# Pool queue for the last batch: row sends issued in pairs with completion waits, and the second mini tile's scatter moved between the two choices

A Trainium2 kernel in raw Bass, reviewed for correctness before it was run.

## The reference

~~~python
import numpy as np
import jax
import jax.numpy as jnp
def _softmax(x, axis=-1):
    return jax.nn.softmax(x, axis=axis)
def _gelu(x):
    return jax.nn.gelu(x, approximate=True)
def _silu(x):
    return jax.nn.silu(x)
def _sigmoid(x):
    return jax.nn.sigmoid(x)
def _layernorm(x, axis=-1, eps=1e-05):
    m = jnp.mean(x, axis=axis, keepdims=True)
    v = jnp.var(x, axis=axis, keepdims=True)
    return (x - m) / jnp.sqrt(v + eps)
def _scatter_add(tgt, idx, src, axis=0):
    return tgt.at[idx].add(src)
def _segment_sum(src, seg, n):
    return jax.ops.segment_sum(src, seg, n)
kernel_name = 'mk_xattn_ffn_d1_seqx_r4_8e2e26'
def setup_inputs(seed: int=0):
    np.random.seed(seed)
    _w = jnp.asarray
    def _rec_inputs():
        import jax
        import jax.numpy as jnp
        _rk = jax.random.key(seed)
        x = -0.0003929 + 0.9999 * jax.random.normal(jax.random.fold_in(_rk, 1), (4, 512, 256), jnp.float32)
        _lenS = 512 - jax.random.randint(jax.random.fold_in(_rk, 7), (4,), 0, max(1, 512 // 4) + 1, jnp.int32)
        _lenS2 = 512 - jax.random.randint(jax.random.fold_in(_rk, 8), (4,), 0, max(1, 512 // 4) + 1, jnp.int32)
        _ctx_768P = jax.random.normal(jax.random.fold_in(_rk, 11), (4, 16, 192), jnp.float32)
        _ctx_768c = jax.random.dirichlet(jax.random.fold_in(_rk, 511), 0.3 * jnp.ones((16,), jnp.float32), (4, 512))
        _ctx_768t = jnp.einsum('bsk,bkd->bsd', _ctx_768c, _ctx_768P)
        _ctx_768t = _ctx_768t * jax.lax.rsqrt(jnp.mean(jnp.square(_ctx_768t)) + 1e-12) * 0.953939
        ctx_768 = -7.36909e-05 + 0.999899 * (_ctx_768t + 0.3 * jax.random.normal(jax.random.fold_in(_rk, 611), (4, 512, 192), jnp.float32))
        return (x, ctx_768)
    x, ctx_768 = _rec_inputs()
    def _L0_xattn_setup():
        import jax, jax.numpy as jnp
        import numpy as np
        IMG_DIM, TXT_DIM, HID = (256, 192, 256)
        B, LQ, LK = (8, 512, 512)
        key = jax.random.key(seed)
        ks = jax.random.split(key, 8)
        s_img = 1.0 / np.sqrt(IMG_DIM)
        s_txt = 1.0 / np.sqrt(TXT_DIM)
        return {'image_features': jax.random.normal(ks[0], (B, LQ, IMG_DIM), jnp.float32), 'text_features': jax.random.normal(ks[1], (B, LK, TXT_DIM), jnp.float32), 'Wq': jax.random.uniform(ks[2], (IMG_DIM, HID), jnp.float32, -s_img, s_img), 'bq': jax.random.uniform(ks[3], (HID,), jnp.float32, -s_img, s_img), 'Wk': jax.random.uniform(ks[4], (TXT_DIM, HID), jnp.float32, -s_txt, s_txt), 'bk': jax.random.uniform(ks[5], (HID,), jnp.float32, -s_txt, s_txt), 'Wv': jax.random.uniform(ks[6], (TXT_DIM, HID), jnp.float32, -s_txt, s_txt), 'bv': jax.random.uniform(ks[7], (HID,), jnp.float32, -s_txt, s_txt)}
    _L0_xattn_all = _L0_xattn_setup()
    _L0_xattn_in = {k: v for k, v in _L0_xattn_all.items() if k in ('Wq', 'bq', 'Wk', 'bk', 'Wv', 'bv')}
    del _L0_xattn_all
    def _L0_ffn_setup():
        import jax, jax.numpy as jnp
        import numpy as np
        B, S, H, M, E, K = (4, 512, 256, 1024, 8, 2)
        key = jax.random.key(seed)
        ks = jax.random.split(key, 6)
        x = jax.random.normal(ks[0], (B, S, H), dtype=jnp.float32)
        Wr = jax.random.normal(ks[1], (E, H), dtype=jnp.float32) * (1.0 / np.sqrt(H))
        W1 = jax.random.normal(ks[2], (E, M, H), dtype=jnp.float32) * np.sqrt(2.0 / (H + M))
        b1 = jax.random.normal(ks[3], (E, M), dtype=jnp.float32) * 1e-06
        W2 = jax.random.normal(ks[4], (E, H, M), dtype=jnp.float32) * np.sqrt(2.0 / (H + M))
        b2 = jax.random.normal(ks[5], (E, H), dtype=jnp.float32) * 1e-06
        return {'x': x, 'Wr': Wr, 'W1': W1, 'b1': b1, 'W2': W2, 'b2': b2}
    _L0_ffn_all = _L0_ffn_setup()
    _L0_ffn_in = {k: v for k, v in _L0_ffn_all.items() if k in ('Wr', 'W1', 'b1', 'W2', 'b2')}
    del _L0_ffn_all
    return {'x': x, 'ctx_768': ctx_768, 'L0_xattn_Wq': _L0_xattn_in['Wq'], 'L0_xattn_bq': _L0_xattn_in['bq'], 'L0_xattn_Wk': _L0_xattn_in['Wk'], 'L0_xattn_bk': _L0_xattn_in['bk'], 'L0_xattn_Wv': _L0_xattn_in['Wv'], 'L0_xattn_bv': _L0_xattn_in['bv'], 'L0_ffn_Wr': _L0_ffn_in['Wr'], 'L0_ffn_W1': _L0_ffn_in['W1'], 'L0_ffn_b1': _L0_ffn_in['b1'], 'L0_ffn_W2': _L0_ffn_in['W2'], 'L0_ffn_b2': _L0_ffn_in['b2']}
def reference(x, ctx_768, L0_xattn_Wq, L0_xattn_bq, L0_xattn_Wk, L0_xattn_bk, L0_xattn_Wv, L0_xattn_bv, L0_ffn_Wr, L0_ffn_W1, L0_ffn_b1, L0_ffn_W2, L0_ffn_b2):
    import jax
    import jax.numpy as jnp
    def _L0_xattn_ref(image_features, text_features, Wq, bq, Wk, bk, Wv, bv):
        import jax, jax.numpy as jnp
        import numpy as np
        IMG_DIM, TXT_DIM, HID = (256, 192, 256)
        B, LQ, LK = (8, 512, 512)
        query = jnp.einsum('bqi,ih->bqh', image_features, Wq) + bq
        key = jnp.einsum('bkt,th->bkh', text_features, Wk) + bk
        value = jnp.einsum('bkt,th->bkh', text_features, Wv) + bv
        scale = 1.0 / jnp.sqrt(jnp.asarray(HID, query.dtype))
        scores = jnp.einsum('bqh,bkh->bqk', query, key) * scale
        weights = jax.nn.softmax(scores, axis=-1)
        attended = jnp.einsum('bqk,bkh->bqh', weights, value)
        return attended
    def _L0_ffn_ref(x, Wr, W1, b1, W2, b2):
        import jax, jax.numpy as jnp
        import numpy as np
        B, S, H, M, E, K = (4, 512, 256, 1024, 8, 2)
        logits = jnp.einsum('bsh,eh->bse', x, Wr)
        probs = jax.nn.softmax(logits, axis=-1)
        top_v, top_i = jax.lax.top_k(probs, K)
        top_v = top_v / jnp.sum(top_v, axis=-1, keepdims=True)
        out = jnp.zeros_like(x)
        for e in range(E):
            w_e = jnp.sum(jnp.where(top_i == e, top_v, 0.0), axis=-1)
            h = jnp.einsum('bsh,mh->bsm', x, W1[e]) + b1[e]
            h = jax.nn.gelu(h, approximate=False)
            y = jnp.einsum('bsm,hm->bsh', h, W2[e]) + b2[e]
            out = out + y * w_e[..., None]
        return out
    x = x + _L0_xattn_ref(_layernorm(x, axis=-1), ctx_768, L0_xattn_Wq, L0_xattn_bq, L0_xattn_Wk, L0_xattn_bk, L0_xattn_Wv, L0_xattn_bv)
    x = x + _L0_ffn_ref(_layernorm(x, axis=-1), L0_ffn_Wr, L0_ffn_W1, L0_ffn_b1, L0_ffn_W2, L0_ffn_b2)
    return x
_drawn_inputs = setup_inputs
def setup_inputs(seed=0):
    import zlib
    import numpy as np
    out = dict(_drawn_inputs(seed))
    spreads = {}
    factors = {'L0_xattn_bq': 4.631, 'L0_xattn_bk': 8.0, 'L0_ffn_b1': 8.0, 'L0_ffn_b2': 8.0}
    for name, (base, spread) in spreads.items():
        noise = np.random.default_rng([zlib.crc32(name.encode()), seed]).standard_normal(out[name].shape)
        drawn = base * np.exp(spread * noise) if base else spread * noise
        out[name] = jnp.asarray(drawn.astype(out[name].dtype))
    for name, factor in factors.items():
        out[name] = (out[name] * factor).astype(out[name].dtype)
    return out
~~~

## The kernel before

This version passed the check below.

Parts that the change does not touch are left out, as marked.

~~~python
import math
from contextlib import ExitStack
import concourse.bass as bass
from concourse import mybir
F32 = mybir.dt.float32
F16 = mybir.dt.float16
BF16 = mybir.dt.bfloat16
I32 = mybir.dt.int32
ALU = mybir.AluOpType
ACT = mybir.ActivationFunctionType
AX = mybir.AxisListType
P = 128
B, LQ, D = 4, 512, 256
LK, TXT = 512, 192
E, M = 8, 1024
EPS = 1e-5
LEAST = -3e38
SCALE = float(D) ** -0.5
QT = LQ // P
KT = LK // P
NT = B * QT
DC = D // P
MC = M // P
TXT2 = TXT - P
FEAT = TXT + 1
PART = [P, FEAT - P]
N = NT * P
META = 4
ROW = D + META
TR = 2 * P
REGION = TR + N
UNITS = 2 * E
RING = 4
STAGE = list(range(RING + 1)) + [(u - RING - 1) % RING for u in range(RING + 1, UNITS)]
XBUF = 3
WARM2 = 5
WARM3 = 6
MQ = MC // 4
FIRST_E = E - 1
MINI = -(-((B - 2) * LQ - FIRST_E * (P - 1)) // P)
EARLY = -(-(2 * (B - 1) * LQ - MINI * P - E * (TR - 1)) // TR)
BLOCKS = (2 * N - MINI * P - EARLY * TR + E * (P - 1)) // P
SINGLES = E - 1
PAIRS = (BLOCKS - SINGLES) // 2
LATE = PAIRS + SINGLES
SLOTS = EARLY + LATE + MINI
FIRST_LATE = MINI + EARLY
SEG = 2 * E
XB = 2
MB = 4
WARM = 14
# ... lines 52 to 57 left out
TILES = expert_tiles()
NTILES = len(TILES)
LAST = NTILES - 1
# ... lines 61 to 70 left out
BEFORE = [sum(halves(k) for k in range(t)) for t in range(NTILES + 1)]
GROUPS = [sum(groups(k) for k in range(t)) for t in range(NTILES + 1)]
# ... lines 73 to 90 left out
def build(nc, x, ctxT, WqT, bq, WkT, WvB, WrT, W1T, b1, W2T, b2, rows, out):
    uses = projection_order()
    with ExitStack() as ctx:
        def psum(name, shape, dt=F32):
            return ctx.enter_context(nc.psum_tensor(name, shape, dt))
        def sem(name):
            return ctx.enter_context(nc.semaphore(name))
        def sb(name, shape, dt=F32, scope=ctx):
            return scope.enter_context(nc.sbuf_tensor(name, shape, dt))
# ... lines 100 to 244 left out
        o_full = sem("o_full")
        x2_ready = sem("x2_ready")
        gap_ready = sem("gap_ready")
        ratio_ready = sem("ratio_ready")
        row_split = sem("row_split")
        pads_set = sem("pads_set")
        chosen_ready = sem("chosen_ready")
        gate_ready = sem("gate_ready")
        sent = [sem(f"sent{i}") for i in range(2)]
        staged_in = [sem(f"staged_in{i}") for i in range(RING + 1)]
        squared = sem("squared")
        scale_ready = sem("scale_ready")
        down_ready = sem("down_ready")
        high_ready = sem("high_ready")
        low_ready = sem("low_ready")
        chain = sem("chain")
        tables_ready = sem("tables_ready")
        spare_set = sem("spare_set")
        stored = sem("stored")
        added = sem("added")
        xt_in = [sem(f"xt_in{i}") for i in range(XB)]
        meta_in = [sem(f"meta_in{i}") for i in range(MB)]
        h_full = sem("h_full")
        g_ready = sem("g_ready")
        gs_ready = sem("gs_ready")
        y_full = sem("y_full")
        y_ready = sem("y_ready")
        g_high = sem("g_high")
        y_biased = sem("y_biased")
        gated = sem("gated")
        warmed = sem("warmed")
        def bank_of(*use):
            return proj[uses[use] % 2]
        def unit_tiles(u):
            e = u // 2
            return (w1h[:, e, :], w1l[:, e, :]) if u % 2 == 0 else (w2h[:, e, :], w2l[:, e, :])
        def rows_in(t):
            return 16 * (t // XB + 1)
        def metas_in(t):
            return 16 * (t // MB + 1)
        def split_of(t, m):
            return GROUPS[t] + m // chunks(t) + 1
        block = ctx.enter_context(nc.Block())
        @block.sync
        def _(sp):
            def load_unit(u):
                earlier = [k for k in range(u) if STAGE[k] == STAGE[u]]
                if earlier:
                    sp.wait_ge(low_ready, earlier[-1] + 1)
                src = W1T[u // 2] if u % 2 == 0 else W2T[u // 2]
                c = DC if u % 2 == 0 else MC
                sp.dma_start(stages[STAGE[u]].rearrange("p (c n) -> p c n", c=c),
                             src.rearrange("(c p) n -> p c n", p=P)).then_inc(staged_in[STAGE[u]], 16)
            def load_ctx(b):
                if b >= 2:
                    sp.wait_ge(s_full, QT * (b - 1))
                sp.dma_start(ctx_sb[b % 2][:, 0, :], ctxT[b, 0:P, :]).then_inc(ctx_in[b % 2], 16)
                sp.dma_start(ctx_sb[b % 2][0:TXT2, 1, :], ctxT[b, P:TXT, :]).then_inc(ctx_in[b % 2], 16)
            def load_x(b):
                if b >= XBUF:
                    sp.wait_ge(xn2_ready, b - XBUF + 1)
                    sp.wait_ge(stored, 16 * (b - XBUF + 1))
                sp.dma_start(x_sb[b % XBUF], x[b].rearrange("(t p) d -> p t d", p=P)).then_inc(x_in[b % XBUF], 16)
            load_x(0)
            sp.dma_start(wqT_sb[:, :, 0:D], WqT.rearrange("(c p) n -> p c n", p=P)).then_inc(wqk_in, 16)
            sp.dma_start(wkT_sb[:, :, 0:FEAT], WkT.rearrange("(c p) n -> p c n", p=P)).then_inc(wqk_in, 16)
            load_ctx(0)
            sp.dma_start(wv_sb[:, 0, :], WvB[0:P, :]).then_inc(wv_in, 16)
            sp.dma_start(wv_sb[0:FEAT - P, 1, :], WvB[P:FEAT, :]).then_inc(wv_in, 16)
            load_unit(0)
            load_unit(1)
            load_x(1)
            sp.dma_start(wr_sb[:], WrT.rearrange("(c p) n -> p c n", p=P)).then_inc(wr_in, 16)
            load_unit(2)
            load_unit(3)
            load_ctx(1)
            load_unit(4)
            sp.wait_ge(proj_full, uses["qb", 0, 0] + 1)
            load_x(2)
            for u in range(5, UNITS):
                load_unit(u)
                if u == 6:
                    load_ctx(2)
                if u == 8:
                    load_x(3)
                if u == 10:
                    load_ctx(3)
            def load_rows(t):
                if t >= XB:
                    sp.wait_ge(h_full, GROUPS[t - XB + 1])
                if t >= MB:
                    sp.wait_ge(added, 16 * BEFORE[t - MB + 1])
                slot, wide = TILES[t], width(t)
                first = sp.value_load(row_of[0:1, slot:slot + 1], min_val=0, max_val=E * REGION - wide)
                sp.dma_start_transpose(xT[:, t % XB, :, 0:wide],
                                       rows[bass.ds(first, wide), 0:D].bitcast(F16)).then_inc(xt_in[t % XB], 16)
                sp.dma_start(xm[:, t % MB, 0:halves(t), :],
                             rows[bass.ds(first, wide), D:ROW].rearrange("(h p) d -> p h d", p=P)).then_inc(meta_in[t % MB], 16)
            sp.wait_ge(tables_ready, 1)
            sp.wait_ge(pads_set, 16 * E)
            for i in range(2):
                sp.wait_ge(sent[i], 16 * QT * 2)
            sp.wait_ge(s_full, QT * B)
            load_rows(0)
            load_rows(1)
            sp.wait_ge(low_ready, UNITS - 1)
            sp.dma_start(b2_sb[:], b2.partition_broadcast(P)).then_inc(b2_in, 16)
            sp.wait_ge(tables_ready, 2)
            sp.wait_ge(sent[0], 16 * QT * 4)
            for t in range(MINI, FIRST_LATE):
                load_rows(t)
            sp.wait_ge(tables_ready, 3)
            for i in range(2):
                sp.wait_ge(sent[i], 16 * QT * 4)
            for t in range(FIRST_LATE, NTILES):
                load_rows(t)
            sp.wait_ge(spare_set, 16)
            sp.wait_ge(stored, 16 * B)
            sp.wait_ge(added, 16 * BEFORE[NTILES])
        @block.gpsimd
        def _(pool):
            nc.gpsimd.memset(busy[:], 1.0).then_inc(busy_set, 1)
            nc.gpsimd.memset(ident[:], 0.0).then_inc(prep, 1)
            nc.gpsimd.memset(ones[:], 1.0).then_inc(prep, 1)
            nc.gpsimd.memset(send[0][:], 0.0).then_inc(prep, 1)
            nc.gpsimd.memset(ones32[:], 1.0)
            nc.gpsimd.memset(half[:], -0.5)
            nc.gpsimd.memset(euler[:], math.e)
            nc.gpsimd.memset(none[:], 0.0)
            nc.gpsimd.memset(again[:], 0.0)
            nc.gpsimd.memset(sq[:], 0.0)
            nc.gpsimd.memset(warm[:], 0.0)
            nc.gpsimd.memset(slot_min[:, PAIRS:LATE], float(PAIRS))
            nc.gpsimd.memset(slot_wide[:, 0:PAIRS], float(TR))
            nc.gpsimd.memset(slot_wide[:, PAIRS:LATE], float(P))
            exact = dict(allow_small_or_imprecise_dtypes=True)
            nc.gpsimd.iota(spare[:], pattern=[[P, 2]], base=N, channel_multiplier=1).then_inc(prep, 1)
            pool.wait_ge(prep, 4)
            nc.gpsimd.tensor_copy(send[0][:, 0:2, ROW - 1:ROW].bitcast(I32),
                                  spare[:].unsqueeze(2)).then_inc(prep, 1)
            nc.gpsimd.affine_select(out=ident[:], in_=ident[:], compare_op=ALU.not_equal, fill=1.0, base=0,
                                    pattern=[[-1, P]], channel_multiplier=1)
            nc.gpsimd.affine_select(out=before[:], in_=ones[:], compare_op=ALU.is_gt, fill=0.0, base=0,
                                    pattern=[[1, P]], channel_multiplier=-1)
            nc.gpsimd.iota(rank8[:], pattern=[[0, QT], [-1, E]], base=E, channel_multiplier=0, **exact)
            nc.gpsimd.iota(token[:], pattern=[[P, NT]], base=0, channel_multiplier=1)
            nc.gpsimd.iota(slot_no[:], pattern=[[1, EARLY]], base=0, channel_multiplier=0, **exact)
            nc.gpsimd.iota(slot_row[:], pattern=[[TR, EARLY]], base=0, channel_multiplier=0, **exact)
            nc.gpsimd.iota(slot_min[:, 0:PAIRS], pattern=[[1, PAIRS]], base=0, channel_multiplier=0, **exact)
            nc.gpsimd.iota(slot_add[:], pattern=[[1, LATE]], base=0, channel_multiplier=0, **exact)
            nc.gpsimd.iota(expert_no[:], pattern=[[1, E]], base=0, channel_multiplier=0, **exact)
            nc.gpsimd.iota(seg_no[:], pattern=[[1, SEG]], base=0, channel_multiplier=0, **exact)
            nc.gpsimd.iota(lane[:], pattern=[[P, 2]], base=0, channel_multiplier=1, **exact)
            nc.gpsimd.iota(base[:], pattern=[[REGION, E]], base=TR, channel_multiplier=0, **exact).then_inc(consts, 1)
            pool.wait_ge(consts, 1)
            def rsqrt(which, b, var, done):
                pool.wait_ge(var, b + 1)
                nc.gpsimd.tensor_tensor(rstd[:, which, b * QT:(b + 1) * QT], vare[:, which, b * QT:(b + 1) * QT],
                                        half[:, b * QT:(b + 1) * QT], ALU.pow).then_inc(done, 1)
            def second_over_first(b):
                pool.wait_ge(gap_ready, b + 1)
                nc.gpsimd.tensor_tensor(ratio[:], euler[:], gap[:], ALU.pow).then_inc(ratio_ready, 1)
            def send_rows(b, k, tiles=range(QT)):
                pool.wait_ge(gate_ready, b + 1)
                pool.wait_ge(row_split, 2 * (b + 1))
                for q in tiles:
                    pool.indirect_dma_start(out=rows, out_offset=bass.IndirectOffsetOnAxis(ap=place[:, b, k, q:q + 1], axis=0),
                                            in_=send[b % 2][:, q, :], in_offset=None).then_inc(sent[b % 2], 16)
            rsqrt(0, 0, ln_var, ln_rstd)
            for b in range(B):
                last = b == B - 1
                if not last:
                    rsqrt(0, b + 1, ln_var, ln_rstd)
                if not b:
                    pool.wait_ge(prep, 5)
                    for e in range(E):
                        pool.dma_start(rows[e * REGION:e * REGION + TR, :].rearrange("(h p) d -> p h d", p=P),
                                       send[0][:, 0:2, :]).then_inc(pads_set, 16)
                    pool.dma_start(out[N:N + TR, :].rearrange("(h p) d -> p h d", p=P),
                                   send[0][:, 0:2, 0:D]).then_inc(spare_set, 16)
                if b:
                    second_over_first(b - 1)
                    send_rows(b - 1, 0)
                if not last:
                    rsqrt(1, b, ln2_var, ln2_rstd)
                if b:
                    send_rows(b - 1, 1)
            rsqrt(1, B - 1, ln2_var, ln2_rstd)
            def scatter(t):
                for r in range(halves(t)):
                    pool.wait_ge(y_ready, BEFORE[t] + r + 1)
                    if r == 0:
                        pool.wait_ge(added, 16 * (BEFORE[t] + r))
                    pool.indirect_dma_start(out=out, out_offset=bass.IndirectOffsetOnAxis(
                                                ap=xm[:, t % MB, r, META - 1:META].bitcast(I32), axis=0),
                                            in_=y2[:, t % 2, r, :], in_offset=None, compute_op=ALU.add).then_inc(added, 16)
            second_over_first(B - 1)
            pool.wait_ge(stored, 16 * (B - 1))
            pool.wait_ge(spare_set, 16)
            scatter(0)
            send_rows(B - 1, 0)
            send_rows(B - 1, 1)
            for t in range(1, FIRST_LATE):
                scatter(t)
            pool.wait_ge(stored, 16 * B)
            for t in range(FIRST_LATE, NTILES):
                scatter(t)
        @block.tensor
        def _(pe):
            pe.wait_ge(busy_set, 1)
            for k in range(WARM):
                nc.tensor.matmul(o_ps[0][:], busy[:, 0:P], busy[:], start=True, stop=True)
            def begin(use):
                n = uses[use]
                if n >= 2:
                    pe.wait_ge(proj_free[n % 2], n // 2)
                return proj[n % 2]
            def taken(use):
                pe.wait_ge(proj_free[uses[use] % 2], uses[use] // 2 + 1)
            def fold():
                pe.wait_ge(wqk_in, 32)
                for c in range(DC):
                    bank = begin(("a", 0, c))
                    for k in range(DC):
                        i = nc.tensor.matmul(bank[:, 0:FEAT], wqT_sb[:, k, c * P:(c + 1) * P], wkT_sb[:, k, 0:FEAT],
                                             start=(k == 0), stop=(k == DC - 1))
                    i.then_inc(proj_full, 1)
                pe.wait_ge(b_in, 32)
                bank = begin(("qb", 0, 0))
                for c in range(2):
                    for k in range(DC):
                        i = nc.tensor.matmul(bank[0:PART[c], c:c + 1], wkT_sb[:, k, c * P:c * P + PART[c]], bq_sb[:, k:k + 1],
                                             start=(k == 0), stop=(k == DC - 1))
                i.then_inc(proj_full, 1)
            def values(b, chunks=range(KT)):
                if b == 0:
                    pe.wait_ge(wv_in, 32)
                    pe.wait_ge(ones_row, 2)
                pe.wait_ge(ctx_in[b % 2], 32 * (b // 2 + 1))
                for k in chunks:
                    bank = begin(("v", b, k))
                    for t in range(2):
                        i = nc.tensor.matmul(bank[:, 0:D], ctx_sb[b % 2][0:PART[t], t, k * P:(k + 1) * P],
                                             wv_sb[0:PART[t], t, :], start=(t == 0), stop=(t == 1))
                    i.then_inc(proj_full, 1)
            def turn_rows(name, b, src):
                for c in range(DC):
                    bank = begin((name, b, c))
                    for q in range(QT):
                        i = nc.tensor.transpose(bank[:, q * P:(q + 1) * P], src[:, q, c * P:(c + 1) * P], ident[:])
                    i.then_inc(proj_full, 1)
            def turn_x(b):
                if b == 0:
                    pe.wait_ge(consts, 1)
                pe.wait_ge(xn_ready, b + 1)
                turn_rows("xt", b, xn)
            def queries(b):
                if b == 0:
                    pe.wait_ge(qb_ready, 1)
                taken(("xt", b, 0))
                taken(("xt", b, 1))
                for c in range(2):
                    bank = begin(("q", b, c))
                    for t in range(DC):
                        i = nc.tensor.matmul(bank[0:PART[c], 0:LQ], a_sb[:, t, c * P:c * P + PART[c]], normT[:, t, :],
                                             start=(t == 0), stop=(t == DC - 1))
                    i.then_inc(proj_full, 1)
            def scores(b, q):
                n = QT * b + q
                if q == 0:
                    taken(("q", b, 0))
                    taken(("q", b, 1))
                if n >= 2:
                    pe.wait_ge(p_ready, n - 1)
                for c in range(DC):
                    i = nc.tensor.matmul(s_ps[n % 2][:, 0:LK], qT[0:PART[c], c, q * P:(q + 1) * P], ctx_sb[b % 2][0:PART[c], c, :],
                                         start=(c == 0), stop=(c == DC - 1))
                i.then_inc(s_full, 1)
            def turn_probs(b, q):
                n = QT * b + q
                pe.wait_ge(p_ready, n + 1)
                if n >= 2:
                    pe.wait_ge(pt_ready, n - 1)
                for k in range(KT):
                    i = nc.tensor.transpose(t_ps[n % 2][:, k * P:(k + 1) * P], probs[:, n % 2, k * P:(k + 1) * P], ident[:])
                i.then_inc(t_full, 1)
            def attend(b, q):
                n = QT * b + q
                pe.wait_ge(pt_ready, n + 1)
                if n >= 2:
                    pe.wait_ge(x2_ready, n - 1)
                for k in range(KT):
                    i = nc.tensor.matmul(o_ps[n % 2][:, 0:D], probsT[:, n % 2, k, :], v_sb[:, k, :],
                                         start=(k == 0), stop=(k == KT - 1))
                i.then_inc(o_full, 1)
            def turn_normal(b):
                pe.wait_ge(xn2_ready, b + 1)
                turn_rows("x2t", b, xn2)
            def logits(b):
                pe.wait_ge(wr_in, 16)
                bank = begin(("logits", b, 0))
                taken(("x2t", b, 0))
                taken(("x2t", b, 1))
                for q in range(QT):
                    for c in range(DC):
                        i = nc.tensor.matmul(bank[:, q * E:(q + 1) * E], normT[:, c, q * P:(q + 1) * P],
                                             wr_sb[:, c, :], start=(c == 0), stop=(c == DC - 1))
                i.then_inc(proj_full, 1)
            def ranks(b):
                bank = begin(("rank", b, 0))
                pe.wait_ge(chosen_ready, b + 1)
                m = chosen[:].rearrange("p q e -> p (q e)")
                n = QT * E
                nc.tensor.matmul(bank[:, 0:n], before[:], m, start=True, stop=False, skip_group_check=True)
                for k in range(1, QT):
                    nc.tensor.matmul(bank[:, k * E:n], ones[:], m[:, 0:n - k * E], start=False, stop=False,
                                     skip_group_check=True)
                for k in range(QT):
                    i = nc.tensor.matmul(bank[:, n:n + E], ones[:], m[:, k * E:(k + 1) * E], start=False,
                                         stop=(k == QT - 1), skip_group_check=True)
                i.then_inc(proj_full, 1)
            def add_all(e):
                if e == 0:
                    pe.wait_ge(b1q_ready, 1)
                pe.wait_ge(squared, 2 * (e + 1))
                bank = begin(("sum", e, 0))
                if e == 0:
                    nc.tensor.matmul(bank[:, 2:2 + UNITS], ones32[:], sq[:, :, 1], start=True, stop=True)
                nc.tensor.matmul(bank[:, 0:2], ones32[:], sq[:, 2 * e:2 * e + 2, 0],
                                 start=True, stop=True).then_inc(proj_full, 1)
            def keep_warm(n, bank=o_ps[0]):
                for k in range(n):
                    nc.tensor.matmul(bank[:], busy[:, 0:P], busy[:], start=True, stop=True)
            b = 0
            fold()
            values(0, range(0, 1))
            turn_x(0)
            values(0, range(1, 3))
            queries(0)
            values(0, range(3, 4))
            scores(b, 0)
            add_all(0)
            scores(b, 1)
            scores(b, 2)
            turn_probs(b, 0)
            scores(b, 3)
            turn_probs(b, 1)
            attend(b, 0)
            attend(b, 1)
            turn_x(b + 1)
            turn_probs(b, 2)
            turn_probs(b, 3)
            queries(b + 1)
            add_all(1)
            attend(b, 2)
            attend(b, 3)
            values(b + 1, range(0, 2))
            values(b + 1, range(2, 4))
            for b in range(1, B - 1):
                scores(b, 0)
                scores(b, 1)
                turn_normal(b - 1)
                turn_probs(b, 0)
                add_all(2 * b)
                scores(b, 2)
                logits(b - 1)
                attend(b, 0)
                turn_probs(b, 1)
                turn_probs(b, 2)
                scores(b, 3)
                turn_x(b + 1)
                attend(b, 1)
                queries(b + 1)
                turn_probs(b, 3)
                attend(b, 2)
                ranks(b - 1)
                add_all(2 * b + 1)
                attend(b, 3)
                values(b + 1, range(0, 2))
                values(b + 1, range(2, 4))
            def hidden(t, e, piece):
                m, part = piece // 2, piece % 2
                if piece == 0:
                    pe.wait_ge(xt_in[t % XB], rows_in(t))
                group = GROUPS[t] + m // chunks(t)
                if m % chunks(t) == 0 and part == 0 and group >= 4:
                    pe.wait_ge(g_ready, group - 3)
                to = (m % chunks(t)) * width(t)
                for k in range(part * 3, part * 3 + 3):
                    w, x_at = ((w1h, 0), (w1h, DC), (w1l, 0))[k // DC]
                    c = k % DC
                    at = c * M + m * P
                    i = nc.tensor.matmul(h_ps[group % 4][:, to:to + width(t)],
                                         w[:, bass.ds(e, 1), at:at + P].rearrange("p a n -> p (a n)"),
                                         xT[:, t % XB, x_at + c, 0:width(t)],
                                         start=(k == 0), stop=(k == 3 * DC - 1))
                if m % chunks(t) == chunks(t) - 1 and part == 1:
                    i.then_inc(h_full, 1)
            def second(t, e, r, m):
                n = BEFORE[t] + r
                if m == 0 and n >= 2:
                    pe.wait_ge(y_biased, n - 1)
                if r == 0 and m % chunks(t) == 0:
# ... lines 648 to 713 left out
            for t in range(MINI, LAST - 1):
                if t + 1 == FIRST_LATE:
                    pe.wait_ge(tables_ready, 3)
                then = expert(t + 1)
# ... lines 718 to 735 left out
        def _(act):
# ... lines 737 to 908 left out
            for t in range(MINI, NTILES):
                if t == FIRST_LATE:
                    act.wait_ge(tables_ready, 3)
                e = expert(t)
# ... lines 913 to 915 left out
        def _(dve):
# ... lines 917 to 983 left out
            def rows_high(b):
                dve.wait_ge(xn2_ready, b + 1)
                if b >= 2:
                    dve.wait_ge(sent[b % 2], 32 * QT * (b // 2))
                if b == 0:
                    dve.wait_ge(pads_set, 16 * E)
# ... lines 990 to 1551 left out
            for t in range(MINI, LAST - 1):
                if t > MINI:
                    result(t - 1, halves(t - 1) - 1, before)
                if t + 1 == FIRST_LATE:
                    dve.wait_ge(tables_ready, 3)
                then = expert(t + 1)
# ... lines 1558 to 1578 left out
def kernel(x, ctx_768, L0_xattn_Wq, L0_xattn_bq, L0_xattn_Wk, L0_xattn_bk, L0_xattn_Wv, L0_xattn_bv,
# ... lines 1580 to 1600 left out
    args = [nc.dram_tensor(n, a.shape, mybir.dt.from_np(a.dtype), kind="ExternalInput").ap() for n, a in arrays.items()]
    out = nc.dram_tensor("out", (N + TR, D), F32, kind="ExternalOutput").ap()
    rows = nc.dram_tensor("rows", (E * REGION, ROW), F32).ap()
# ... lines 1604 to 1607 left out
~~~

## The change

The last batch's token rows used to go out as eight back-to-back indirect DMAs, with every scatter after the first queued behind them. The change issues them two at a time and waits for each pair to land before starting the next, so that few row sends are in flight at once. Once the first choice's rows are out, the second mini tile's result is scattered into `out` before the second choice's rows are sent. The remaining early tiles follow in the old order.

~~~diff
--- before.py
+++ after.py
@@ -441,11 +441,17 @@
             second_over_first(B - 1)
             pool.wait_ge(stored, 16 * (B - 1))
             pool.wait_ge(spare_set, 16)
             scatter(0)
-            send_rows(B - 1, 0)
-            send_rows(B - 1, 1)
-            for t in range(1, FIRST_LATE):
+            for k in range(2):
+                for q in range(0, QT, 2):
+                    if k or q:
+                        landed = QT * B + QT * k + q
+                        pool.wait_ge(sent[(B - 1) % 2], 16 * landed)
+                    send_rows(B - 1, k, range(q, q + 2))
+                if k == 0:
+                    scatter(1)
+            for t in range(2, FIRST_LATE):
                 scatter(t)
             pool.wait_ge(stored, 16 * B)
             for t in range(FIRST_LATE, NTILES):
                 scatter(t)
~~~

## The check

The check is the build for the chip, then a run in the instruction-level simulator with its race detector on. The run must end, and the outputs must be finite and agree with the reference within bounds. The ways it can end:

A. it passes
B. a data race: two accesses to the same memory (SBUF, PSUM or DRAM) that nothing orders, a PSUM bank conflict among them
C. a semaphore race: a wait that different increments can meet, or an increment or clear that is not ordered with a wait and can change what the wait sees
D. deadlock or hang: instructions wait on each other for ever, whether the build finds the cycle, the simulator stops, or the run times out
E. NaN or inf turns up in an output or on the way
F. wrong values: finite, but they differ from the reference by more than the check allows
G. a read of memory that was never written or still holds another tile's data, or an access out of bounds
H. the build refuses the kernel: no space, an operand or instruction that the hardware rules do not allow, or a check of the builder such as low-precision accumulation
I. the chip stops the program with an error

## The review, before the run

Only the Pool stream changes, between `scatter(0)` and the loop over early tiles. The objects involved are `sent[1]`, `added`, `y_ready`, `send[1]`, `rows` and `out`.

**Counts on `sent[1]` (least trusted).** The new wait is `pool.wait_ge(sent[(B - 1) % 2], 16 * landed)` with `landed = QT * B + QT * k + q`.
- With B = 4 the semaphore is `sent[1]`. The only visible increments come from `send_rows`, 16 for each tile `q`.
- Batches 1 and 3 use `sent[1]`. Batch 1 sends QT = 4 tiles for each of two choices, which is 8 DMAs and a value of 128.
- Three unchanged lines confirm this unit. SP waits for `16 * QT * 2` = 128 on each semaphore after batches 0 and 1. DVE waits for `32 * QT * (b // 2)`, which is 128 at b = 2. SP waits for `16 * QT * 4` = 256 for everything.

The trips of the new loop:
- k=0, q=0: no wait. Tiles 0 and 1 are sent, so `sent[1]` can reach (8 + 2) * 16 = 160.
- k=0, q=2: `landed` = 16 + 0 + 2 = 18, so the wait is for 288.

The value can be at most 160 at that point, because the next sends sit behind the wait in the same in-order queue. Even the total over the whole kernel is 16 DMAs * 16 = 256, which is below 288.

The base should be the 8 DMAs of the one earlier batch on this semaphore, `2 * QT * ((B - 1) // 2)`. `QT * B` is 16, the semaphore's final DMA count. With a base of 8 the waits would be 160, 192 and 224, all of which can be met.

No other engine can rescue the wait. The left-out lines would have to increment `sent[1]` for that, and the existing exact counts on SP and DVE argue against it.

**Consequence.** Pool stops before tiles 2 and 3 of the first choice. `scatter(1)` is never issued, so `added` stays at 16. SP's `load_rows(5)` needs `added` >= 16 * BEFORE[2] = 32, and its wait for `sent[1]` >= 256 cannot pass either. PE, ACT and DVE then run dry waiting for later tiles.

**Moving `scatter(1)` up: safe.**
- MINI = ceil((1024 - 889) / 128) = 2, so tile 1 is a one-half mini tile. SP loads it after `tables_ready` 1 and after batches 0 and 1 have been sent.
- Its rows therefore do not depend on batch 3's sends.
- Its wait for `added` >= 16 is met by `scatter(0)`.
- `stored` >= 16 * (B - 1) and `spare_set` were already waited for above.
- The early loop now starts at 2, so no tile is scattered twice or skipped.

**Buffers: safe.**
- `send[1]` is read by the same DMAs as before, after the same `gate_ready` and `row_split` waits. Calling `send_rows` four times only repeats waits that are already satisfied.
- `range(q, q + 2)` over q = 0, 2 covers all four tiles once for each k.
- The destinations in `rows` come from the same `place` columns.

**Race detector.** Everything issued before the stuck wait is the old prefix: `scatter(0)` and two of the old sends. No new pair of accesses arises there. A wait that is never satisfied gives no ambiguity about which increments met it.

**Numerics, shapes, space: unchanged.** No new tensor, instruction kind or dtype appears.

Chances: A 2%, B 1%, C 1%, D 95%, E 0%, F 0%, G 0%, H 1%, I 0%.

Forecast: D

## The result

The version deadlocked.

~~~text
DeadlockException: Deadlock detected!
simulate(): machine quiescent with 5 timeline(s) still parked — deadlock:
  core 0 I-11081: parked on SemWait { wait: SyncWait { sync_type: semaphore, id: 157, ant_name: Some("added"), wait_mode: sem_ge_imm, wait_value: Some(32), wait_reg: None }, receive_overhead_ns: 11 }
  core 0 I-222: parked on SemWait { wait: SyncWait { sync_type: semaphore, id: 157, ant_name: Some("added"), wait_mode: sem_ge_imm, wait_value: Some(32), wait_reg: None }, receive_overhead_ns: 0 }
  core 0 I-2859: parked on SemWait { wait: SyncWait { sync_type: semaphore, id: 159, ant_name: Some("xt_in1"), wait_mode: sem_ge_imm, wait_value: Some(48), wait_reg: None }, receive_overhead_ns: 12 }
  core 0 I-831: parked on SemWait { wait: SyncWait { sync_type: semaphore, id: 142, ant_name: Some("sent1"), wait_mode: sem_ge_imm, wait_value: Some(288), wait_reg: None }, receive_overhead_ns: 8 }
  core 0 I-8648: parked on SemWait { wait: SyncWait { sync_type: semaphore, id: 164, ant_name: Some("h_full"), wait_mode: sem_ge_imm, wait_value: Some(17), wait_reg: None }, receive_overhead_ns: 4 }
  Core 0: PL waits for an instruction of its own.
  Core 0: PL is stuck at I-831 (EventSemaphore, just before kernel.py:411): sent1 (Sem142) is 160 and must be >= 288. PL I-834 (DMACopy, kernel.py:411) would add 16, but comes 2 instructions after this wait, on the same engine; 5 more instructions would add to it.
  Core 0: ACT is stuck at I-8648 (EventSemaphore, just before kernel.py:883): h_full (Sem164) is 16 and must be >= 17. PE I-2903 (Matmult, kernel.py:643) would add 1, but comes 20 instructions after I-2859, where PE is stuck; 61 more instructions would add to it.
  Core 0: SP is stuck at I-222 (TensorLoad, kernel.py:338): added (Sem157) is 16 and must be >= 32. PL I-842 (DMACopy, kernel.py:438) would add 16, but comes 7 instructions after I-831, where PL is stuck; 37 more instructions would add to it.
  Core 0: DVE is stuck at I-11081 (EventSemaphore, just before kernel.py:1430): added (Sem157) is 16 and must be >= 32. PL I-842 (DMACopy, kernel.py:438) would add 16, but comes 7 instructions after I-831, where PL is stuck; 37 more instructions would add to it.
  Core 0: PE is stuck at I-2859 (EventSemaphore, just before kernel.py:643): xt_in1 (Sem159) is 32 and must be >= 48. SP I-236 (DmaTransposeAnt, kernel.py:339) would add 16, but comes 4 instructions after I-222, where SP is stuck; 9 more instructions would add to it.
~~~

## The repair

A later version passed the same check. Against the failing version:

~~~diff
--- before.py
+++ after.py
@@ -439,19 +439,19 @@
                                                 ap=xm[:, t % MB, r, META - 1:META].bitcast(I32), axis=0),
                                             in_=y2[:, t % 2, r, :], in_offset=None, compute_op=ALU.add).then_inc(added, 16)
             second_over_first(B - 1)
             pool.wait_ge(stored, 16 * (B - 1))
             pool.wait_ge(spare_set, 16)
             scatter(0)
             for k in range(2):
                 for q in range(0, QT, 2):
                     if k or q:
-                        landed = QT * B + QT * k + q
+                        landed = 2 * QT * ((B - 1) // 2) + QT * k + q
                         pool.wait_ge(sent[(B - 1) % 2], 16 * landed)
                     send_rows(B - 1, k, range(q, q + 2))
                 if k == 0:
                     scatter(1)
             for t in range(2, FIRST_LATE):
                 scatter(t)
             pool.wait_ge(stored, 16 * B)
             for t in range(FIRST_LATE, NTILES):
                 scatter(t)
~~~

## Why

**The fault.** The cause is the base of the new count:

`landed = QT * B + QT * k + q`
`pool.wait_ge(sent[(B - 1) % 2], 16 * landed)`

With B = 4 the semaphore is `sent[1]`. In the code shown only `send_rows` increments it, through `sent[b % 2]`, so only batches 1 and 3 count there. Each sends QT = 4 tiles for two choices, which is 8 DMAs of 16 per batch and 256 over the whole kernel. `QT * B` is 16 DMAs: everything the semaphore will ever receive, not what came before the last batch.

**Order on Pool.**
1. Batch 1's sends bring `sent1` to 128.
2. `scatter(0)` is issued, which brings `added` to 16.
3. Trip k=0, q=0 has no wait on `sent1` and sends two tiles, so `sent1` goes to 160.
4. Trip k=0, q=2 waits for 16 * (16 + 0 + 2) = 288.

The message shows these numbers: "sent1 (Sem142) is 160 and must be >= 288". Six sends remain, I-834 and "5 more instructions". All of them come after I-831 on the same in-order engine, so Pool waits for an instruction of its own. Even those six would only reach 160 + 96 = 256. The two later waits, 320 and 352, were never reached and could not be met either.

**The other engines follow.** `scatter(1)` comes after the wait in code order. Its DMA is I-842, the first add to `added` behind I-831.
- SP stands at the wait in `load_rows` for `added` >= 32. That is t = 5, since 16 * BEFORE[2] = 32 when tiles 0 and 1 have one half each.
- DVE stands at another wait for `added` >= 32, in a part left out.
- PE waits for `xt_in1` >= 48. That is `rows_in(5)`, and SP would supply it behind its own stuck wait.
- ACT waits for `h_full` >= 17, which PE would supply behind its own.

Pool holds up SP and DVE, SP holds up PE, and PE holds up ACT. Nothing upstream holds Pool.

**The repair.** One line changes:

`landed = 2 * QT * ((B - 1) // 2) + QT * k + q`

The base is now 8, the DMAs of the one earlier batch on this semaphore. The waits become 160, 192 and 224. Each equals 16 times the number of sends already issued on `sent[1]`, so each can be met and is met only when all of them have landed.

This cures the fault. The pairing and its waits remain and do what they were added to do, with the right count. The loop shape, `send_rows(B - 1, k, range(q, q + 2))`, the earlier `scatter(1)` and `range(2, FIRST_LATE)` are untouched by the repair. They pass with it, so they had no part in the hang.

**Not settled.** No run shows whether waiting between pairs makes the kernel faster, nor what the DVE wait at kernel.py:1430 protects.

## On a chip

It would hang on the chip too: by the code, Pool waits in its own in-order queue for 288 on a semaphore whose increments total 256, with the last 96 behind the wait. The Trainium skill's page "Debugging Trainium Hangs" lists unsatisfiable semaphore waits among the causes of a kernel hang, which the runtime would report as a timeout or, by the same page, as status 1204; no chip run is shown.

## The review in hindsight

The review was right, and the deciding step was to put the new wait beside the increments issued before it: "The value can be at most 160 at that point" against a wait for 288. It confirmed the unit from unchanged lines, SP's `16 * QT * 2` and DVE's `32 * QT * (b // 2)`. It also gave the base that the repair uses, `2 * QT * ((B - 1) // 2)`, with the waits 160, 192 and 224. The tool shows 160 and 288 exactly.

It placed SP correctly at `load_rows(5)` with `added` at 16, and cleared the moved `scatter(1)`, which the repaired run bears out.

One small slip: "PE, ACT and DVE then run dry waiting for later tiles." PE and ACT do, but DVE is parked directly on `added` >= 32. The line that shows this is left out above, and it does not touch the verdict.

## What to carry to other kernels

When semaphores are split by parity or slot, such as `sent[b % 2]`, count only the increments that go to that one semaphore; here it got half of the batches. For every wait added to a stream, write down the value the increments before it can reach and the total over the whole kernel. A wait above the total can never pass, and a wait on the engine's own later DMAs hangs it even when the total is large enough. Existing waits on the same semaphore give the right unit to compare with.
